# A change to a kernel

A Trainium2 kernel in Tile. Each change is traced through the code before it is run; then its result is given, and at the end why.

## The inputs

The reference program's inputs, by name, type and shape:

~~~text
x: float32 [4, 8, 512, 512]
L0_conv_Wq: float32 [512, 512]
L0_conv_bnq_g: float32 [512]
L0_conv_bnq_b: float32 [512]
L0_conv_bnq_m: float32 [512]
L0_conv_bnq_v: float32 [512]
L0_conv_Wk: float32 [512, 512]
L0_conv_bnk_g: float32 [512]
L0_conv_bnk_b: float32 [512]
L0_conv_bnk_m: float32 [512]
L0_conv_bnk_v: float32 [512]
L0_conv_Wv: float32 [512, 512]
L0_conv_bnv_g: float32 [512]
L0_conv_bnv_b: float32 [512]
L0_conv_bnv_m: float32 [512]
L0_conv_bnv_v: float32 [512]
L0_conv_Wp: float32 [512, 512]
L0_conv_bnp_g: float32 [512]
L0_conv_bnp_b: float32 [512]
L0_conv_bnp_m: float32 [512]
L0_conv_bnp_v: float32 [512]
L0_conv_bias_table: float32 [1023, 8]
L0_conv_gate_scale: float32 [512]
L0_conv_gate_shift: float32 [512]
L1_conv_w: float32 [8, 1, 13, 13]
L2_conv_weight: float32 [8, 8, 3, 3]
L2_conv_bias: float32 [8]
L3_conv_weight: float32 [8, 8, 3, 3]
L3_conv_bias: float32 [8]
~~~

## The kernel

This version passes the check below. Parts that the changes do not touch are left out, as marked.

~~~python
import math
from contextlib import ExitStack
import numpy as np
import concourse.bass as bass
import concourse.tile as tile
from concourse import bass_isa, mybir
from concourse._compat import with_exitstack
from concourse.masks import make_identity
F32 = mybir.dt.float32
BF16 = mybir.dt.bfloat16
F16 = mybir.dt.float16
F32R = mybir.dt.float32r
AF = mybir.ActivationFunctionType
ALU = mybir.AluOpType
AX = mybir.AxisListType
PSUM = bass.MemoryType.PSUM
P = 128
T, B, N, D, H = 4, 8, 512, 512, 8
DH = D // H
NC = N // P
G = 4
PAIR = B // G
EPS = 1e-5
MAX_Q = 127.0
ROUND = 12582912.0
K1, R1 = 13, 6
PH, NV = 4, D // 4
W1_IN, W1_OUT = 28, 16
W1_N = N // W1_OUT
X1_R, X1_U = N + 2 * R1, (D + 2 * R1) // PH
SHIFTS = 4
K1_P, M1 = W1_IN * PH, W1_OUT * PH
# ... lines 33 to 36 left out
BN = [f"L0_conv_bn{n}_{s}" for n in "qkvp" for s in "gbmv"]
COLS = BN + ["L0_conv_gate_scale", "L0_conv_gate_shift"]
# ... lines 39 to 46 left out
    same = (group[:, None] == group[None, :]).astype(np.float32)
# ... lines 48 to 54 left out
    c128 = np.concatenate(
        [block, same, ind, mask2.reshape(P, -1), eye.reshape(P, -1)], 1
    )
# ... lines 58 to 62 left out
def network(ctx: ExitStack, tc: tile.TileContext, i: dict, out: bass.AP):
    nc = tc.nc
    x_in = i["x"]
    x1d = [[tc.dram_tile([X1_R, PH * X1_U], F32, name=f"x1_{t}_{b}") for b in range(B)] for t in range(T)]
    x2d = [tc.dram_tile([B * N, D], F32, name=f"x2_{t}") for t in range(T)]
    const = ctx.enter_context(tc.tile_pool(name="const", bufs=1))
    small = ctx.enter_context(tc.tile_pool(name="small", bufs=2))
    n_c = i["c128"].shape[1] - SHIFTS * M1
    c128 = const.tile([P, n_c], F32, name="c128")
    nc.sync.dma_start(c128, i["c128"][:, :n_c])
    at = 0
    def part(n):
        nonlocal at
        at += n
        return c128[:, at - n : at]
    block, same, ind = part(P), part(P), part(G)
    mask2 = part(W2_N * 2)
    ident = const.tile([P, P], F32, name="ident")
    make_identity(nc, ident)
    n_half = PAIR * N * 2
    avg = const.tile([P, P], F32, name="avg")
    nc.vector.memset(avg, 1.0 / n_half)
    avg_quarter = const.tile([P, P], F32, name="avg_quarter")
    nc.vector.memset(avg_quarter, 0.5 / n_half)
    avg_same = const.tile([P, P], F32, name="avg_same")
    nc.vector.tensor_scalar_mul(avg_same, same, 1.0 / n_half)
    neg_half = const.tile([P, 4 * G], F32, name="neg_half")
    nc.vector.memset(neg_half, -0.5)
    def group_stats(stats, n_groups, n, mask, weights, psum, name, n_each=D // 2):
        mean, m2 = stats[:, :, :, 1], stats[:, :, :, 2]
        gs = [P, n_groups]
        buf = small.tile([P, n_groups, n], F32, tag="gbuf", name=f"gbuf_{name}")
        part_sum = small.tile(gs, F32, tag="gsum", name=f"gsum_{name}")
        m = small.tile(gs, F32, tag="gmean", name=f"gmean_{name}")
        r = small.tile(gs, F32, tag="grstd", name=f"grstd_{name}")
        masks = mask.unsqueeze(1).to_broadcast([P, n_groups, n]) if mask is not None else None
        def over_partitions(src):
            nc.vector.tensor_reduce(part_sum, src, AX.X, ALU.add)
            ps = psum.tile(gs, F32, tag="misc", name=f"gps_{name}")
            nc.tensor.matmul(ps, lhsT=weights, rhs=part_sum, start=True, stop=True)
            return ps
        if mask is None:
            nc.vector.tensor_copy(m, over_partitions(mean))
        else:
            nc.vector.tensor_mul(buf, mean, masks)
            nc.vector.tensor_copy(m, over_partitions(buf))
        nc.vector.tensor_sub(buf, mean, m.unsqueeze(2).to_broadcast([P, n_groups, n]))
        nc.vector.tensor_mul(buf, buf, buf)
        nc.vector.scalar_tensor_tensor(
            buf, m2, 1.0 / n_each, buf, op0=ALU.mult, op1=ALU.add
        )
        if mask is not None:
            nc.vector.tensor_mul(buf, buf, masks)
        nc.vector.tensor_scalar_add(r, over_partitions(buf), EPS)
        nc.gpsimd.tensor_tensor(r, r, neg_half[:, :n_groups], op=ALU.pow)
        return m, r
    st1 = [const.tile([P, T, PAIR, NC, 2, 6], F32, name=f"st1_{g}") for g in range(G)]
    band1d = tc.dram_tile([K1_P, B * SHIFTS * M1], F32, name="band1d")
    with ExitStack() as s:
        layer0(s, tc, i, x_in, x1d, ident, block, avg, group_stats, st1, band1d)
    late = ctx.enter_context(tc.tile_pool(name="late", bufs=1))
    st2 = late.tile([P, T, B, W1_N // 2 // N_PS1, 6], F32, name="st2")
    hi = late.tile([P, T, B], F32, name="hi")
    lo = late.tile([P, T, B], F32, name="lo")
# ... lines 127 to 132 left out
def layer0(s, tc, i, x_in, x1d, ident, block, avg, group_stats, st1, band1d):
    nc = tc.nc
    half_scale = 0.5 / math.sqrt(D)
    ps_mm = s.enter_context(tc.tile_pool(name="ps_mm", bufs=2, space=PSUM))
    ps_b = s.enter_context(tc.tile_pool(name="ps_b", bufs=2, space=PSUM))
    ps_1 = s.enter_context(tc.tile_pool(name="ps_1", bufs=1, space=PSUM))
    wpool = s.enter_context(tc.tile_pool(name="w0", bufs=1))
    wT = {}
    for n in "vkq":
        wT[n] = wpool.tile([P, NC, D], F32, name=f"w_{n}")
        nc.scalar.dma_start(wT[n], i[f"wT_{n}"].rearrange("(c p) e -> p c e", p=P))
    cols = wpool.tile([P, len(COLS), NC], F32, name="cols")
    nc.scalar.dma_start(cols.rearrange("p a b -> p (a b)"), i["cols"])
    wpT = [wpool.tile([P, NC, D], F32R, name=f"wp_{j}") for j in range(2)]
    toep = [wpool.tile([P, H, NC * P + N - P], BF16, name=f"toep_{j}") for j in range(3)]
    c_twice = {n: wpool.tile([P, D], F32, name=f"c2_{n}") for n in "vkp"}
    a_half = wpool.tile([P, 4, NC], F32, name="a_half")
    c_half = wpool.tile([P, 4, NC], F32, name="c_half")
    with ExitStack() as s1:
        bands1(s1, tc, i, band1d, ps_mm)
    with tc.tile_pool(name="prep", bufs=2) as prep:
        def split(dst, src, n):
            rest = prep.tile([P, n], F32, tag="rest", name="rest")
            nc.scalar.copy(dst[0], src)
            nc.vector.tensor_sub(rest, src, dst[0])
            nc.scalar.copy(dst[1], rest)
            nc.vector.tensor_sub(rest, rest, dst[1])
            nc.scalar.copy(dst[2], rest)
        bn = cols[:, :16, :].rearrange("p (n s) c -> p n s c", s=4)
        neg_half = prep.tile([P, 4, NC], F32, name="nh0", bufs=1)
        nc.vector.memset(neg_half, -0.5)
        nc.vector.tensor_scalar_add(a_half, bn[:, :, 3, :], EPS)
        nc.gpsimd.tensor_tensor(a_half, a_half, neg_half, op=ALU.pow)
        nc.vector.tensor_mul(a_half, a_half, bn[:, :, 0, :])
        wp32 = prep.tile([P, NC, D], F32, name="wp32", bufs=1)
        nc.scalar.dma_start(wp32, i["wT_p"].rearrange("(c p) e -> p c e", p=P))
        gate_scale, gate_shift = cols[:, 16, :], cols[:, 17, :]
        shift = ps_1.tile([P, NC], F32, tag="misc", name="shift")
        for e in range(NC):
            for k in range(NC):
                nc.tensor.matmul(
                    shift[:, e : e + 1],
                    lhsT=wp32[:, k, e * P : (e + 1) * P],
                    rhs=gate_shift[:, k : k + 1],
                    start=k == 0,
                    stop=k == NC - 1,
                )
        nc.vector.tensor_scalar_mul(c_half, bn[:, :, 2, :], -1.0)
        nc.vector.tensor_add(c_half[:, 3, :], c_half[:, 3, :], shift)
        nc.vector.tensor_mul(c_half, c_half, a_half)
        nc.vector.tensor_add(c_half, c_half, bn[:, :, 1, :])
        nc.vector.tensor_scalar_mul(c_half, c_half, 0.5)
        nc.vector.tensor_scalar_mul(a_half, a_half, 0.5)
        ones = prep.tile([P, P], F32, name="ones", bufs=1)
        nc.vector.memset(ones, 1.0)
        def along_free(cols):
            ps = ps_mm.tile([P, D], F32, tag="mm", name="ps_free")
            for c in range(NC):
                diag = prep.tile([P, P], F32, tag="diag", name="diag")
                nc.vector.tensor_scalar_mul(diag, ident, cols[:, c : c + 1])
                nc.tensor.matmul(
                    ps[:, c * P : (c + 1) * P], lhsT=ones, rhs=diag, start=True, stop=True
                )
            return ps
        def phases(x):
            return x.rearrange("p (v g) -> p g v", g=PH)
        for n in "vk":
            j = "qkvp".index(n)
            scale = along_free(a_half[:, j, :])
            for k in range(NC):
                nc.vector.tensor_mul(wT[n][:, k, :], wT[n][:, k, :], scale)
            nc.scalar.mul(c_twice[n], along_free(c_half[:, j, :]), 2.0)
        nc.scalar.mul(
            c_twice["p"].rearrange("p (g v) -> p g v", g=PH), phases(along_free(c_half[:, 3, :])), 2.0
        )
        scale = prep.tile([P, D], F32, name="scale_p", bufs=1)
        nc.scalar.copy(scale, along_free(a_half[:, 3, :]))
        for k in range(NC):
            wp = prep.tile([P, D], F32, tag="wp_k", name="wp_k")
            nc.vector.scalar_tensor_tensor(
                wp.rearrange("p (g v) -> p g v", g=PH), phases(wp32[:, k, :]),
                gate_scale[:, k : k + 1], phases(scale), op0=ALU.mult, op1=ALU.mult,
            )
            nc.scalar.copy(wpT[0][:, k, :], wp)
            nc.vector.tensor_sub(wp, wp, wpT[0][:, k, :].bitcast(F32))
            nc.scalar.copy(wpT[1][:, k, :], wp)
        n_u = toep[0].shape[2]
        table = i["table"]
        for h in range(H):
            hankel = prep.tile([P, n_u], F32, tag="hankel", name=f"hankel_{h}")
            nc.scalar.dma_start(
                hankel, bass.AP(table.tensor, h * (2 * N - 1), [[1, P], [1, n_u]])
            )
            split([w[:, h, :] for w in toep], hankel[:, ::-1], n_u)
    xp = s.enter_context(tc.tile_pool(name="x0", bufs=10))
    sp = s.enter_context(tc.tile_pool(name="s0", bufs=3))
    x1p = s.enter_context(tc.tile_pool(name="x1p", bufs=2))
    state = s.enter_context(tc.tile_pool(name="state", bufs=1))
    work = s.enter_context(tc.tile_pool(name="work", bufs=1))
    h_of = {n: state.tile([P, NC, N], F32, name=f"h_{n}") for n in "qkvop"}
    def load_stats(g, t, pair, stats):
        xt = x_in[t, g * PAIR + pair].rearrange("(c p) w -> p c w", p=P)
        for c in range(NC):
            xs = sp.tile([P, D], F32, tag="xs", name=f"xs_{g}_{t}_{pair}_{c}")
            nc.sync.dma_start(xs, xt[:, c, :])
            nc.vector.bn_stats(stats[:, t, pair, c, :], xs)
    def new_stats(g):
        return sp.tile([P, T, PAIR, NC, 6], F32, tag="st0", name=f"st0_{g}", bufs=2)
    def load_x(b, t):
        got = []
        for c in range(NC):
            xt = xp.tile([P, D], F32, tag="x", name=f"x_{b}_{t}_{c}")
            nc.sync.dma_start(xt, x_in[t, b, c * P : (c + 1) * P, :])
            got.append(xt)
        return got
    def fire(v, h, t, c_col, spikes):
        nc.vector.tensor_scalar(spikes, v, 1.0, None, op0=ALU.is_ge)
        if t < T - 1:
            nc.vector.scalar_tensor_tensor(v, v, 1.0, v, op0=ALU.is_lt, op1=ALU.mult)
            if c_col is None:
                nc.scalar.mul(h, v, 0.5)
            else:
                nc.scalar.activation(h, v, AF.Identity, bias=c_col, scale=0.5)
    def neuron_q(ps, c, t, spikes):
        a_col, c_col = a_half[:, 0, c : c + 1], c_half[:, 0, c : c + 1]
        h = h_of["q"][:, c, :]
        v = work.tile([P, N], F32, tag="v", name="v_q", bufs=3)
        if t == 0:
            nc.vector.tensor_scalar(v, ps, a_col, c_col, op0=ALU.mult, op1=ALU.add)
        else:
            nc.vector.scalar_tensor_tensor(v, ps, a_col, h, op0=ALU.mult, op1=ALU.add)
        fire(v, h, t, c_col, spikes)
    def potential(ps, n, c, t):
        before = c_twice[n] if t == 0 else h_of[n][:, c, :]
        v = work.tile([P, D], F32, tag="v", name=f"v_{n}", bufs=3)
        nc.vector.scalar_tensor_tensor(v, before, 0.5, ps, op0=ALU.mult, op1=ALU.add)
        return v
    def keep(v, n, c, t):
        if t < T - 1:
            h = h_of[n][:, c, :]
            nc.vector.scalar_tensor_tensor(h, v, 1.0, v, op0=ALU.is_lt, op1=ALU.mult)
            nc.gpsimd.tensor_add(h, h, c_twice[n])
    def transposed(xt, t, m, r):
        xn = []
        for k in range(NC):
            ps = ps_1.tile([P, N], F32, tag="xT", name="ps_xT", bufs=2)
            for c in range(NC):
                nc.tensor.transpose(
                    ps[:, c * P : (c + 1) * P], xt[c][:, k * P : (k + 1) * P], ident
                )
            xk = work.tile([P, N], F32, tag="xn", name="xn", bufs=4)
            nc.vector.tensor_scalar(
                xk, ps, m[:, t : t + 1], r[:, t : t + 1], op0=ALU.subtract, op1=ALU.mult
            )
            xn.append(xk)
        return xn
    def project_in(xn, t):
        got = {
            "q": work.tile([P, NC, N], F16, tag="q", name="q"),
            "k": work.tile([P, NC, D], BF16, tag="k", name="k"),
            "v": work.tile([P, NC, D], BF16, tag="vtok", name="vtok"),
        }
        for n in "vk":
            for c in range(NC):
                ps = ps_mm.tile([P, D], F32, tag="mm", name="ps_in")
                for k in range(NC):
                    nc.tensor.matmul(
                        ps, lhsT=xn[k][:, c * P : (c + 1) * P], rhs=wT[n][:, k, :],
                        start=k == 0, stop=k == NC - 1,
                    )
                v = potential(ps, n, c, t)
                nc.vector.tensor_scalar(got[n][:, c, :], v, 1.0, None, op0=ALU.is_ge)
                keep(v, n, c, t)
        for e in range(NC):
            ps = ps_mm.tile([P, N], F32, tag="mm", name="ps_in")
            for k in range(NC):
                nc.tensor.matmul(
                    ps, lhsT=wT["q"][:, k, e * P : (e + 1) * P], rhs=xn[k],
                    start=k == 0, stop=k == NC - 1,
                )
            neuron_q(ps, e, t, got["q"][:, e, :])
        return got
    def attend(got, t):
        q, k, v = got["q"], got["k"], got["v"]
        kv = ps_1.tile([P, NC, P], F32, tag="misc", name="ps_kv")
        for j in range(NC):
            cut = slice(j * P, (j + 1) * P)
            for c in range(NC):
                nc.tensor.matmul(
                    kv[:, j, :], lhsT=k[:, c, cut], rhs=v[:, c, cut],
                    start=c == 0, stop=c == NC - 1,
                )
        kvb = work.tile([P, NC, P], F16, tag="kvb", name="kvb")
        nc.vector.tensor_mul(kvb, kv, block.unsqueeze(1).to_broadcast([P, NC, P]))
        spikes = work.tile([P, NC, N], F32R, tag="so", name="so")
        for j in range(NC):
            pa = ps_1.tile([P, N], F32, tag="pa", name="ps_a")
            pb = ps_b.tile([P, N], F32, tag="pb", name="ps_b")
            nc.tensor.matmul(pa, lhsT=kvb[:, j, :], rhs=q[:, j, :], start=True, stop=True)
            for c in range(NC):
                u = P * (NC - 1 - c)
                for z in range(3):
                    for two in range(2):
                        h = 2 * j + two
                        nc.tensor.matmul(
                            pb[two * DH : (two + 1) * DH, :],
                            lhsT=v[:, c, h * DH : (h + 1) * DH],
                            rhs=toep[z][:, h, u : u + N],
                            start=c == 0 and z == 0,
                            stop=c == NC - 1 and z == 2,
                        )
            h = h_of["o"][:, j, :]
            w = work.tile([P, N], F32, tag="v", name="v_o", bufs=3)
            if t == 0:
                nc.scalar.mul(w, pa, half_scale)
            else:
                nc.vector.scalar_tensor_tensor(
                    w, pa, half_scale, h, op0=ALU.mult, op1=ALU.add
                )
            nc.vector.scalar_tensor_tensor(w, pb, 0.5, w, op0=ALU.mult, op1=ALU.add)
            fire(w, h, t, None, spikes[:, j, :])
        return spikes
    def project_out(so, xt, b, t):
        dst = x1d[t][b]
        last = D + 2 * R1 - 1
        for c in range(NC):
            ps = ps_mm.tile([P, D], F32, tag="mm", name="ps_out")
            for k in range(NC):
                for z in range(2):
                    nc.tensor.matmul(
                        ps, lhsT=so[:, k, c * P : (c + 1) * P], rhs=wpT[z][:, k, :],
                        start=k == 0 and z == 0, stop=k == NC - 1 and z == 1,
                    )
            v = potential(ps, "p", c, t)
            x1 = x1p.tile([P, PH, X1_U], F32, tag="x1", name=f"x1s_{b}_{t}_{c}")
            by_phase = xt[c].rearrange("p (v g) -> p g v", g=PH)
            for z in range(2):
                f, u = (2 * z + R1) % PH, (2 * z + R1) // PH
                own = x1[:, f : f + 2, u : u + NV]
                two = slice(2 * z, 2 * z + 2)
                nc.vector.scalar_tensor_tensor(
                    own, v.rearrange("p (g v) -> p g v", g=PH)[:, two, :], 1.0,
                    by_phase[:, two, :], op0=ALU.is_ge, op1=ALU.add,
                )
                nc.vector.bn_stats(st1[b // PAIR][:, t, b % PAIR, c, z, :], own)
            keep(v, "p", c, t)
            for f in range(PH):
                right = D + R1 + (f - R1 - D) % PH
                for first, end, mirror in ((f, R1, 2 * R1), (right, last + 1, 2 * (last - R1))):
                    n = len(range(first, end, PH))
                    u, fm, um = first // PH, (mirror - first) % PH, (mirror - first) // PH
                    nc.gpsimd.tensor_copy(
                        x1[:, f, u : u + n], x1[:, fm, um - n + 1 : um + 1][:, ::-1]
                    )
            flat = x1.rearrange("p f u -> p (f u)")
            at = R1 + c * P
            nc.gpsimd.dma_start(dst[at : at + P, :], flat)
            for n in range(R1):
                if c == 0:
                    nc.sync.dma_start(dst[n : n + 1, :], flat[R1 - n : R1 - n + 1, :])
                if c == NC - 1:
                    row = P - 1 - R1 + n
                    nc.sync.dma_start(dst[X1_R - 1 - n : X1_R - n, :], flat[row : row + 1, :])
    steps = [(b, t) for b in range(B) for t in range(T)]
    stats = new_stats(0)
    for t in range(T):
        for pair in range(PAIR):
            load_stats(0, t, pair, stats)
    xs = {0: load_x(*steps[0]), 1: load_x(*steps[1])}
    norm = group_stats(
        stats.rearrange("p t b c (h z) -> p t (b c h) z", z=3), T, PAIR * NC * 2, None, avg,
        ps_1, "x0",
    )
    got = project_in(transposed(xs[0], steps[0][1], *norm), steps[0][1])
    for n, (b, t) in enumerate(steps):
        g, in_group = divmod(n, PAIR * T)
        if g + 1 < G and in_group < PAIR * T - 1:
            if in_group == 0:
                stats = new_stats(g + 1)
                load_stats(g + 1, 0, 0, stats)
            load_stats(g + 1, *divmod(in_group + 1, PAIR), stats)
        if n + 2 < len(steps):
            xs[n + 2] = load_x(*steps[n + 2])
        if n + 1 < len(steps):
            if (n + 1) % (PAIR * T) == 0:
                norm = group_stats(
                    stats.rearrange("p t b c (h z) -> p t (b c h) z", z=3), T, PAIR * NC * 2,
                    None, avg, ps_1, f"x0_{g + 1}",
                )
            xn = transposed(xs[n + 1], steps[n + 1][1], *norm)
        so = attend(got, t)
        if n + 1 < len(steps):
            got = project_in(xn, steps[n + 1][1])
        project_out(so, xs.pop(n), b, t)
def bands1(s, tc, i, band1d, psum):
    nc = tc.nc
    pool = s.enter_context(tc.tile_pool(name="b1", bufs=1))
    c13 = pool.tile([K1, i["c13"].shape[1]], F32, name="c13")
    nc.scalar.dma_start(c13, i["c13"])
    w1 = pool.tile([K1, B, K1 + 2 * (PH - 1)], F32, name="w1")
    nc.vector.memset(w1, 0.0)
    taps = w1[:, :, PH - 1 : PH - 1 + K1]
    nc.scalar.dma_start(taps, i["w1"].rearrange("k (c d) -> k c d", c=B))
    band = pool.tile([K1_P, B, SHIFTS, M1], F32, name="band1")
    n_r = 4
    n_s = SHIFTS * PH
    c13 = c13.rearrange("k (f j) -> k f j", f=PH)
    for r0 in range(0, W1_OUT, n_r):
        ps = psum.tile([K1_P, n_r, B, n_s], F32, tag="mm", name="ps_band")
        for r in range(r0, r0 + n_r):
            at = (W1_OUT - 1 - r) * PH
            for f in range(PH):
                nc.tensor.matmul(
                    ps[:, r - r0, :, :].rearrange("p c z -> p (c z)"),
                    lhsT=c13[:, f, at : at + K1_P],
                    rhs=w1[:, :, f : f + n_s],
                    start=f == 0,
                    stop=f == PH - 1,
                )
        for z in range(SHIFTS):
            copy = nc.vector.tensor_copy if z % 2 else nc.scalar.copy
            copy(
                band[:, :, z, r0 * PH : (r0 + n_r) * PH].rearrange("p c (r o) -> p c r o", o=PH),
                ps[:, :, :, z * PH : (z + 1) * PH].rearrange("p r c o -> p c r o")[:, :, :, ::-1],
            )
    nc.scalar.dma_start(band1d, band.rearrange("p c s m -> p (c s m)"))
def layer1(s, tc, i, x1d, x2d, avg, group_stats, st1, st2, hi, lo, band1d):
    nc = tc.nc
    ps_c = s.enter_context(tc.tile_pool(name="ps_c", bufs=4, space=PSUM))
    ps_1 = s.enter_context(tc.tile_pool(name="ps_2", bufs=1, space=PSUM))
    xp = s.enter_context(tc.tile_pool(name="x1", bufs=3))
    op = s.enter_context(tc.tile_pool(name="o1", bufs=2))
    bp = s.enter_context(tc.tile_pool(name="bt1", bufs=2))
    row = PH * X1_U
    n_half = W1_N // 2
    wpool = s.enter_context(tc.tile_pool(name="w1", bufs=1))
    band = wpool.tile([K1_P, B, SHIFTS, M1], F32, name="band1")
    nc.scalar.dma_start(band.rearrange("p c s m -> p (c s m)"), band1d)
    eye = wpool.tile([K1_P, SHIFTS, M1], F32, name="eye")
# ... lines 472 to 475 left out
    taps = wpool.tile([K1, B, K1], F32, name="taps")
    nc.scalar.dma_start(taps, i["w1"].rearrange("k (c d) -> k c d", c=B))
    rows = wpool.tile([K1, B], F32, name="w1_rows")
    nc.vector.tensor_reduce(rows, taps, AX.X, ALU.add)
    ones = wpool.tile([K1, P], F32, name="ones")
    nc.vector.memset(ones, 1.0)
    ps = ps_1.tile([P, B], F32, tag="misc", name="ps_sum")
    nc.tensor.matmul(ps, lhsT=ones, rhs=rows, start=True, stop=True)
    w_sum = wpool.tile([P, B], F32, name="w_sum")
    nc.vector.tensor_copy(w_sum, ps)
    for g in range(G):
# ... lines 487 to 490 left out
        mr = bp.tile([P, T], F32, tag="mr", name=f"mr_{g}")
        nc.vector.tensor_mul(mr, m, r)
        for b in range(g * PAIR, (g + 1) * PAIR):
            off = bp.tile([P, T], F32, tag="off", name=f"off_{b}")
# ... lines 495 to 497 left out
            for t in range(T):
                src = x1d[t][b]
                xt = xp.tile([K1_P, W1_N, X1_U], F32, tag="x", name=f"x1_{b}_{t}")
# ... lines 501 to 509 left out
                bt = bp.tile([K1_P, SHIFTS, M1], F32, tag="bt", name=f"bt_{b}_{t}")
# ... lines 511 to 513 left out
                xo = op.tile([P, n_half // N_PS1, N_PS1 * NV], F32, tag="xo", name=f"xo1_{b}_{t}")
                for a in range(n_half // N_PS1):
                    ps = ps_c.tile([P, N_PS1 * NV], F32, tag="conv", name="ps_conv1")
# ... lines 517 to 546 left out
):
    nc = tc.nc
    ps_2 = s.enter_context(tc.tile_pool(name="ps_q", bufs=3, space=PSUM))
    ps_3 = s.enter_context(tc.tile_pool(name="ps_r", bufs=3, space=PSUM))
    ps_1 = s.enter_context(tc.tile_pool(name="ps_3", bufs=1, space=PSUM))
    wpool = s.enter_context(tc.tile_pool(name="w2", bufs=1))
    def col(name, n=1):
        return wpool.tile([P, n], F32, name=name)
    n_taps = 3 * B
    c24 = wpool.tile([n_taps, i["c24"].shape[1]], F32, name="c24")
    nc.scalar.dma_start(c24, i["c24"])
    w2 = wpool.tile([n_taps, n_taps], F32, name="w2t")
    nc.scalar.dma_start(w2, i["w2"])
    w3 = wpool.tile([n_taps, n_taps], F32, name="w3t")
# ... lines 561 to 564 left out
    def banded(w, dtype, name):
        band = wpool.tile([P, 3, P], dtype, name=name)
        ps = ps_1.tile([P, W2_ROWS, n_taps], F32, tag="misc", name=f"ps_{name}")
        for row in range(W2_ROWS):
# ... lines 569 to 578 left out
    wall = wpool.tile([P, n_taps * n_taps], F32, name="wall")
# ... lines 580 to 606 left out
    for name, src in (("m2", m), ("r2", r)):
        own = wpool.tile([P, T, G], F32, name=f"{name}_own")
# ... lines 609 to 618 left out
    x3p = s.enter_context(tc.tile_pool(name="x3", bufs=2))
    xp = s.enter_context(tc.tile_pool(name="x2", bufs=2))
    work = s.enter_context(tc.tile_pool(name="work2", bufs=2))
    n_at_once = 3
    groups = [range(k, min(k + n_at_once, W2_N - 1)) for k in range(0, W2_N - 1, n_at_once)]
    groups.append(range(W2_N - 1, W2_N))
    def conv(ps, band, x):
        for at, n, dx, g, v in (
            (0, PH, 1, 0, 1), (1, PH - 1, 0, 0, 1), (0, 1, 0, PH - 1, 0),
            (0, PH - 1, 2, 1, 1), (PH - 1, 1, 2, 0, 2),
        ):
            nc.tensor.matmul(
                ps[:, at * NV : (at + n) * NV], lhsT=band[:, dx, :],
                rhs=x[:, g : g + n, v : v + NV],
                start=dx == 1, stop=(dx, n) == (2, 1),
            )
    def edges(x, n):
        flat = x.rearrange("p n g v -> p n (g v)")
        first, last = (PH - 1) * (NV + 2), NV + 1
        nc.gpsimd.memset(flat[:, :n, last : first + 1 : first - last], 0.0)
    def layer2(t, x3, st3, ks):
        n = len(ks)
        xt = xp.tile([P, n_at_once, D], F32, tag="x", name=f"x2_{t}_{ks[0]}")[:, :n, :]
        src = x2d[t]
# ... lines 643 to 649 left out
        y = work.tile([P, n_at_once, D], F32, tag="y", name="y2", bufs=1)[:, :n, :]
# ... lines 651 to 655 left out
        xq = work.tile([P, n_at_once, PH, NV + 2], BF16, tag="xq", name="xq")
# ... lines 657 to 661 left out
        for j, k in enumerate(ks):
            ps = ps_2.tile([P, D], F32, tag="conv2", name="ps_conv2")
# ... lines 664 to 669 left out
    def halos(x3):
        last = W2_N - 1
        nc.sync.dma_start(x3[0:B, 1:last, :], x3[W2_STEP * B : (W2_STEP + 1) * B, 0 : last - 1, :])
        nc.sync.dma_start(x3[P - B : P, 0 : last - 1, :], x3[B : 2 * B, 1:last, :])
        row = W2_VALID[last][0]
        nc.sync.dma_start(x3[P - B : P, last - 1, :], x3[row * B : (row + 1) * B, last, :])
    def layer3(t, x3, m3, r3, k):
        xn = work.tile([P, 1, PH, NV + 2], F32, tag="xn3", name="xn3", bufs=3)
# ... lines 678 to 682 left out
        ps = ps_3.tile([P, D], F32, tag="conv3", name="ps_conv3")
        conv(ps, band3, xn[:, 0, :, :])
        o = work.tile([P, D], F32, tag="o3", name="o3", bufs=3)
# ... lines 686 to 690 left out
        row = W2_START[k]
# ... lines 692 to 694 left out
    before = None
    for t in range(T + 1):
        x3 = st3 = None
        if t < T:
            x3 = x3p.tile([P, W2_N, D], F32, tag="x3", name=f"x3_{t}")
            st3 = work.tile([P, W2_N, 6], F32, tag="st3", name=f"st3_{t}")
# ... lines 701 to 713 left out
        before = (x3, st3)
def kernel(**inputs):
# ... lines 716 to 718 left out
    c128, c13, c24 = shape_constants()
    taps = (2, 1, 3, 0)
    arrays = {
# ... lines 722 to 728 left out
        "b2": np.tile(a["L2_conv_bias"], W2_ROWS)[:, None],
        "b3": np.tile(a["L3_conv_bias"], W2_ROWS)[:, None],
# ... lines 731 to 736 left out
    aps = {
        k: nc.dram_tensor(f"in_{k}", v.shape, F32, kind="ExternalInput").ap()
        for k, v in arrays.items()
    }
    out = nc.dram_tensor("out_0", (T, B, N, D), F32, kind="ExternalOutput").ap()
    with tile.TileContext(nc) as tc:
        network(tc, aps, out)
    got = run_bass_kernel_spmd(nc, [{f"in_{k}": v for k, v in arrays.items()}], core_ids=[0])
    return got.results[0]["out_0"]
~~~

## The check

Each version is built for the chip and then run in the instruction-level simulator with its race detector on. The run must end, and the outputs must be finite and agree with the reference within bounds. A version can fail by a data race, a semaphore race, a deadlock, NaN or inf, wrong values, a read of memory that it has not written, or a refusal by the build. The simulator fills memory that was never written with NaN and refuses most reads of bytes that still belong to an earlier tile. Tile gives a tile its slot at its first write; tiles of one tag take their slots in the order in which the code first writes them, while other ready work may be reordered; a deadlock over slots is found when the kernel is built.

## Change 1, to the kernel above

~~~diff
--- before.py
+++ after.py
@@ -69,7 +69,7 @@
     small = ctx.enter_context(tc.tile_pool(name="small", bufs=2))
     n_c = i["c128"].shape[1] - SHIFTS * M1
     c128 = const.tile([P, n_c], F32, name="c128")
-    nc.sync.dma_start(c128, i["c128"][:, :n_c])
+    nc.gpsimd.dma_start(c128, i["c128"][:, :n_c])
     at = 0
     def part(n):
         nonlocal at
@@ -137,35 +137,76 @@
     ps_b = s.enter_context(tc.tile_pool(name="ps_b", bufs=2, space=PSUM))
     ps_1 = s.enter_context(tc.tile_pool(name="ps_1", bufs=1, space=PSUM))
     wpool = s.enter_context(tc.tile_pool(name="w0", bufs=1))
-    wT = {}
-    for n in "vkq":
-        wT[n] = wpool.tile([P, NC, D], F32, name=f"w_{n}")
-        nc.scalar.dma_start(wT[n], i[f"wT_{n}"].rearrange("(c p) e -> p c e", p=P))
+    wT = {n: wpool.tile([P, NC, D], F32, name=f"w_{n}") for n in "vkq"}
     cols = wpool.tile([P, len(COLS), NC], F32, name="cols")
-    nc.scalar.dma_start(cols.rearrange("p a b -> p (a b)"), i["cols"])
     wpT = [wpool.tile([P, NC, D], F32R, name=f"wp_{j}") for j in range(2)]
     toep = [wpool.tile([P, H, NC * P + N - P], BF16, name=f"toep_{j}") for j in range(3)]
     c_twice = {n: wpool.tile([P, D], F32, name=f"c2_{n}") for n in "vkp"}
     a_half = wpool.tile([P, 4, NC], F32, name="a_half")
     c_half = wpool.tile([P, 4, NC], F32, name="c_half")
-    with ExitStack() as s1:
-        bands1(s1, tc, i, band1d, ps_mm)
-    with tc.tile_pool(name="prep", bufs=2) as prep:
-        def split(dst, src, n):
-            rest = prep.tile([P, n], F32, tag="rest", name="rest")
-            nc.scalar.copy(dst[0], src)
-            nc.vector.tensor_sub(rest, src, dst[0])
-            nc.scalar.copy(dst[1], rest)
-            nc.vector.tensor_sub(rest, rest, dst[1])
-            nc.scalar.copy(dst[2], rest)
-        bn = cols[:, :16, :].rearrange("p (n s) c -> p n s c", s=4)
-        neg_half = prep.tile([P, 4, NC], F32, name="nh0", bufs=1)
+    xp = s.enter_context(tc.tile_pool(name="x0", bufs=10))
+    small0 = s.enter_context(tc.tile_pool(name="s0", bufs=4))
+    x1p = s.enter_context(tc.tile_pool(name="x1p", bufs=2))
+    state = s.enter_context(tc.tile_pool(name="state", bufs=1))
+    work = s.enter_context(tc.tile_pool(name="work", bufs=1))
+    def load_weights(n):
+        nc.scalar.dma_start(wT[n], i[f"wT_{n}"].rearrange("(c p) e -> p c e", p=P))
+    nc.scalar.dma_start(cols.rearrange("p a b -> p (a b)"), i["cols"])
+    bn = cols[:, :16, :].rearrange("p (n s) c -> p n s c", s=4)
+    ones = wpool.tile([P, P], F32, name="ones")
+    nc.vector.memset(ones, 1.0)
+    def batch_norms():
+        neg_half = wpool.tile([P, 4, NC], F32, name="nh0")
         nc.vector.memset(neg_half, -0.5)
         nc.vector.tensor_scalar_add(a_half, bn[:, :, 3, :], EPS)
         nc.gpsimd.tensor_tensor(a_half, a_half, neg_half, op=ALU.pow)
         nc.vector.tensor_mul(a_half, a_half, bn[:, :, 0, :])
-        wp32 = prep.tile([P, NC, D], F32, name="wp32", bufs=1)
+        nc.vector.tensor_scalar_mul(a_half, a_half, 0.5)
+        c = c_half[:, :3, :]
+        nc.vector.scalar_tensor_tensor(
+            c, bn[:, :3, 2, :], -1.0, a_half[:, :3, :], op0=ALU.mult, op1=ALU.mult
+        )
+        nc.vector.scalar_tensor_tensor(
+            c, bn[:, :3, 1, :], 0.5, c, op0=ALU.mult, op1=ALU.add
+        )
+    def along_free(cols):
+        ps = ps_mm.tile([P, D], F32, tag="mm", name="ps_free")
+        for c in range(NC):
+            diag = work.tile([P, P], F32, tag="diag", name="diag", bufs=2)
+            nc.vector.tensor_scalar_mul(diag, ident, cols[:, c : c + 1])
+            nc.tensor.matmul(
+                ps[:, c * P : (c + 1) * P], lhsT=ones, rhs=diag, start=True, stop=True
+            )
+        return ps
+    def phases(x):
+        return x.rearrange("p (v g) -> p g v", g=PH)
+    def prepare_in(n):
+        j = "qkvp".index(n)
+        scale = along_free(a_half[:, j, :])
+        for k in range(NC):
+            nc.vector.tensor_mul(wT[n][:, k, :], wT[n][:, k, :], scale)
+        nc.scalar.mul(c_twice[n], along_free(c_half[:, j, :]), 2.0)
+    def prepare_bias():
+        n_u = toep[0].shape[2]
+        table = i["table"]
+        hankel = state.tile([P, 2, n_u], F32, tag="h_o", name="hankel")
+        rest = state.tile([P, 2, n_u], F32, tag="h_p", name="rest")
+        for h in range(H):
+            src, r = hankel[:, h % 2, :], rest[:, h % 2, :]
+            nc.scalar.dma_start(
+                src, bass.AP(table.tensor, h * (2 * N - 1), [[1, P], [1, n_u]])
+            )
+            dst = [w[:, h, :] for w in toep]
+            nc.scalar.copy(dst[0], src[:, ::-1])
+            nc.vector.tensor_sub(r, src[:, ::-1], dst[0])
+            nc.scalar.copy(dst[1], r)
+            nc.vector.tensor_sub(r, r, dst[1])
+            nc.scalar.copy(dst[2], r)
+    def load_out():
+        wp32 = work.tile([P, NC, D], F32, tag="so", name="wp32")
         nc.scalar.dma_start(wp32, i["wT_p"].rearrange("(c p) e -> p c e", p=P))
+        return wp32
+    def prepare_out(wp32):
         gate_scale, gate_shift = cols[:, 16, :], cols[:, 17, :]
         shift = ps_1.tile([P, NC], F32, tag="misc", name="shift")
         for e in range(NC):
@@ -177,38 +218,17 @@
                     start=k == 0,
                     stop=k == NC - 1,
                 )
-        nc.vector.tensor_scalar_mul(c_half, bn[:, :, 2, :], -1.0)
-        nc.vector.tensor_add(c_half[:, 3, :], c_half[:, 3, :], shift)
-        nc.vector.tensor_mul(c_half, c_half, a_half)
-        nc.vector.tensor_add(c_half, c_half, bn[:, :, 1, :])
-        nc.vector.tensor_scalar_mul(c_half, c_half, 0.5)
-        nc.vector.tensor_scalar_mul(a_half, a_half, 0.5)
-        ones = prep.tile([P, P], F32, name="ones", bufs=1)
-        nc.vector.memset(ones, 1.0)
-        def along_free(cols):
-            ps = ps_mm.tile([P, D], F32, tag="mm", name="ps_free")
-            for c in range(NC):
-                diag = prep.tile([P, P], F32, tag="diag", name="diag")
-                nc.vector.tensor_scalar_mul(diag, ident, cols[:, c : c + 1])
-                nc.tensor.matmul(
-                    ps[:, c * P : (c + 1) * P], lhsT=ones, rhs=diag, start=True, stop=True
-                )
-            return ps
-        def phases(x):
-            return x.rearrange("p (v g) -> p g v", g=PH)
-        for n in "vk":
-            j = "qkvp".index(n)
-            scale = along_free(a_half[:, j, :])
-            for k in range(NC):
-                nc.vector.tensor_mul(wT[n][:, k, :], wT[n][:, k, :], scale)
-            nc.scalar.mul(c_twice[n], along_free(c_half[:, j, :]), 2.0)
+        c = c_half[:, 3, :]
+        nc.vector.tensor_sub(c, shift, bn[:, 3, 2, :])
+        nc.vector.tensor_mul(c, c, a_half[:, 3, :])
+        nc.vector.scalar_tensor_tensor(c, bn[:, 3, 1, :], 0.5, c, op0=ALU.mult, op1=ALU.add)
         nc.scalar.mul(
-            c_twice["p"].rearrange("p (g v) -> p g v", g=PH), phases(along_free(c_half[:, 3, :])), 2.0
-        )
-        scale = prep.tile([P, D], F32, name="scale_p", bufs=1)
+            c_twice["p"].rearrange("p (g v) -> p g v", g=PH), phases(along_free(c)), 2.0
+        )
+        scale = work.tile([P, D], F32, tag="v", name="scale_p", bufs=3)
         nc.scalar.copy(scale, along_free(a_half[:, 3, :]))
         for k in range(NC):
-            wp = prep.tile([P, D], F32, tag="wp_k", name="wp_k")
+            wp = work.tile([P, D], F32, tag="v", name="wp_k", bufs=3)
             nc.vector.scalar_tensor_tensor(
                 wp.rearrange("p (g v) -> p g v", g=PH), phases(wp32[:, k, :]),
                 gate_scale[:, k : k + 1], phases(scale), op0=ALU.mult, op1=ALU.mult,
@@ -216,35 +236,23 @@
             nc.scalar.copy(wpT[0][:, k, :], wp)
             nc.vector.tensor_sub(wp, wp, wpT[0][:, k, :].bitcast(F32))
             nc.scalar.copy(wpT[1][:, k, :], wp)
-        n_u = toep[0].shape[2]
-        table = i["table"]
-        for h in range(H):
-            hankel = prep.tile([P, n_u], F32, tag="hankel", name=f"hankel_{h}")
-            nc.scalar.dma_start(
-                hankel, bass.AP(table.tensor, h * (2 * N - 1), [[1, P], [1, n_u]])
-            )
-            split([w[:, h, :] for w in toep], hankel[:, ::-1], n_u)
-    xp = s.enter_context(tc.tile_pool(name="x0", bufs=10))
-    sp = s.enter_context(tc.tile_pool(name="s0", bufs=3))
-    x1p = s.enter_context(tc.tile_pool(name="x1p", bufs=2))
-    state = s.enter_context(tc.tile_pool(name="state", bufs=1))
-    work = s.enter_context(tc.tile_pool(name="work", bufs=1))
-    h_of = {n: state.tile([P, NC, N], F32, name=f"h_{n}") for n in "qkvop"}
-    def load_stats(g, t, pair, stats):
-        xt = x_in[t, g * PAIR + pair].rearrange("(c p) w -> p c w", p=P)
-        for c in range(NC):
-            xs = sp.tile([P, D], F32, tag="xs", name=f"xs_{g}_{t}_{pair}_{c}")
-            nc.sync.dma_start(xs, xt[:, c, :])
-            nc.vector.bn_stats(stats[:, t, pair, c, :], xs)
-    def new_stats(g):
-        return sp.tile([P, T, PAIR, NC, 6], F32, tag="st0", name=f"st0_{g}", bufs=2)
-    def load_x(b, t):
+    def load_x(b, t, name):
         got = []
         for c in range(NC):
-            xt = xp.tile([P, D], F32, tag="x", name=f"x_{b}_{t}_{c}")
+            xt = xp.tile([P, D], F32, tag="x", name=f"{name}_{b}_{t}_{c}")
             nc.sync.dma_start(xt, x_in[t, b, c * P : (c + 1) * P, :])
             got.append(xt)
         return got
+    def count(xt, stats, pair):
+        for c in range(NC):
+            nc.vector.bn_stats(stats[:, pair, c, :], xt[c])
+    def norm_of(g, t, stats):
+        return group_stats(
+            stats.rearrange("p b c (h z) -> p (b c h) z", z=3).unsqueeze(1), 1, PAIR * NC * 2,
+            None, avg, ps_1, f"x0_{g}_{t}",
+        )
+    def new_stats(g, t):
+        return small0.tile([P, PAIR, NC, 6], F32, tag="st0", name=f"st0_{g}_{t}")
     def fire(v, h, t, c_col, spikes):
         nc.vector.tensor_scalar(spikes, v, 1.0, None, op0=ALU.is_ge)
         if t < T - 1:
@@ -272,46 +280,33 @@
             h = h_of[n][:, c, :]
             nc.vector.scalar_tensor_tensor(h, v, 1.0, v, op0=ALU.is_lt, op1=ALU.mult)
             nc.gpsimd.tensor_add(h, h, c_twice[n])
-    def transposed(xt, t, m, r):
-        xn = []
-        for k in range(NC):
-            ps = ps_1.tile([P, N], F32, tag="xT", name="ps_xT", bufs=2)
-            for c in range(NC):
-                nc.tensor.transpose(
-                    ps[:, c * P : (c + 1) * P], xt[c][:, k * P : (k + 1) * P], ident
-                )
-            xk = work.tile([P, N], F32, tag="xn", name="xn", bufs=4)
-            nc.vector.tensor_scalar(
-                xk, ps, m[:, t : t + 1], r[:, t : t + 1], op0=ALU.subtract, op1=ALU.mult
-            )
-            xn.append(xk)
-        return xn
-    def project_in(xn, t):
-        got = {
+    def transposed(xt, k, m, r):
+        ps = ps_1.tile([P, N], F32, tag="xT", name="ps_xT", bufs=2)
+        for c in range(NC):
+            nc.tensor.transpose(
+                ps[:, c * P : (c + 1) * P], xt[c][:, k * P : (k + 1) * P], ident
+            )
+        xk = work.tile([P, N], F32, tag="xn", name="xn", bufs=6)
+        nc.vector.tensor_scalar(xk, ps, m, r, op0=ALU.subtract, op1=ALU.mult)
+        return xk
+    def new_spikes():
+        return {
             "q": work.tile([P, NC, N], F16, tag="q", name="q"),
             "k": work.tile([P, NC, D], BF16, tag="k", name="k"),
             "v": work.tile([P, NC, D], BF16, tag="vtok", name="vtok"),
         }
-        for n in "vk":
-            for c in range(NC):
-                ps = ps_mm.tile([P, D], F32, tag="mm", name="ps_in")
-                for k in range(NC):
-                    nc.tensor.matmul(
-                        ps, lhsT=xn[k][:, c * P : (c + 1) * P], rhs=wT[n][:, k, :],
-                        start=k == 0, stop=k == NC - 1,
-                    )
-                v = potential(ps, n, c, t)
-                nc.vector.tensor_scalar(got[n][:, c, :], v, 1.0, None, op0=ALU.is_ge)
-                keep(v, n, c, t)
-        for e in range(NC):
-            ps = ps_mm.tile([P, N], F32, tag="mm", name="ps_in")
-            for k in range(NC):
-                nc.tensor.matmul(
-                    ps, lhsT=wT["q"][:, k, e * P : (e + 1) * P], rhs=xn[k],
-                    start=k == 0, stop=k == NC - 1,
-                )
-            neuron_q(ps, e, t, got["q"][:, e, :])
-        return got
+    def project_in(n, c, xn, got, t):
+        ps = ps_mm.tile([P, D], F32, tag="mm", name="ps_in")
+        cut = slice(c * P, (c + 1) * P)
+        for k in range(NC):
+            lhsT, rhs = (wT["q"][:, k, cut], xn[k]) if n == "q" else (xn[k][:, cut], wT[n][:, k, :])
+            nc.tensor.matmul(ps, lhsT=lhsT, rhs=rhs, start=k == 0, stop=k == NC - 1)
+        if n == "q":
+            neuron_q(ps, c, t, got["q"][:, c, :])
+        else:
+            v = potential(ps, n, c, t)
+            nc.vector.tensor_scalar(got[n][:, c, :], v, 1.0, None, op0=ALU.is_ge)
+            keep(v, n, c, t)
     def attend(got, t):
         q, k, v = got["q"], got["k"], got["v"]
         kv = ps_1.tile([P, NC, P], F32, tag="misc", name="ps_kv")
@@ -328,7 +323,11 @@
         for j in range(NC):
             pa = ps_1.tile([P, N], F32, tag="pa", name="ps_a")
             pb = ps_b.tile([P, N], F32, tag="pb", name="ps_b")
-            nc.tensor.matmul(pa, lhsT=kvb[:, j, :], rhs=q[:, j, :], start=True, stop=True)
+            for two in range(2):
+                out = slice(two * DH, (two + 1) * DH)
+                nc.tensor.matmul(
+                    pa[out, :], lhsT=kvb[:, j, out], rhs=q[:, j, :], start=True, stop=True
+                )
             for c in range(NC):
                 u = P * (NC - 1 - c)
                 for z in range(3):
@@ -352,88 +351,127 @@
             nc.vector.scalar_tensor_tensor(w, pb, 0.5, w, op0=ALU.mult, op1=ALU.add)
             fire(w, h, t, None, spikes[:, j, :])
         return spikes
-    def project_out(so, xt, b, t):
+    def project_out(so, c, xt, b, t):
         dst = x1d[t][b]
         last = D + 2 * R1 - 1
-        for c in range(NC):
-            ps = ps_mm.tile([P, D], F32, tag="mm", name="ps_out")
-            for k in range(NC):
-                for z in range(2):
-                    nc.tensor.matmul(
-                        ps, lhsT=so[:, k, c * P : (c + 1) * P], rhs=wpT[z][:, k, :],
-                        start=k == 0 and z == 0, stop=k == NC - 1 and z == 1,
-                    )
-            v = potential(ps, "p", c, t)
-            x1 = x1p.tile([P, PH, X1_U], F32, tag="x1", name=f"x1s_{b}_{t}_{c}")
-            by_phase = xt[c].rearrange("p (v g) -> p g v", g=PH)
+        ps = ps_mm.tile([P, D], F32, tag="mm", name="ps_out")
+        for k in range(NC):
             for z in range(2):
-                f, u = (2 * z + R1) % PH, (2 * z + R1) // PH
-                own = x1[:, f : f + 2, u : u + NV]
-                two = slice(2 * z, 2 * z + 2)
-                nc.vector.scalar_tensor_tensor(
-                    own, v.rearrange("p (g v) -> p g v", g=PH)[:, two, :], 1.0,
-                    by_phase[:, two, :], op0=ALU.is_ge, op1=ALU.add,
-                )
-                nc.vector.bn_stats(st1[b // PAIR][:, t, b % PAIR, c, z, :], own)
-            keep(v, "p", c, t)
-            for f in range(PH):
-                right = D + R1 + (f - R1 - D) % PH
-                for first, end, mirror in ((f, R1, 2 * R1), (right, last + 1, 2 * (last - R1))):
-                    n = len(range(first, end, PH))
-                    u, fm, um = first // PH, (mirror - first) % PH, (mirror - first) // PH
-                    nc.gpsimd.tensor_copy(
-                        x1[:, f, u : u + n], x1[:, fm, um - n + 1 : um + 1][:, ::-1]
-                    )
-            flat = x1.rearrange("p f u -> p (f u)")
-            at = R1 + c * P
-            nc.gpsimd.dma_start(dst[at : at + P, :], flat)
-            for n in range(R1):
-                if c == 0:
-                    nc.sync.dma_start(dst[n : n + 1, :], flat[R1 - n : R1 - n + 1, :])
-                if c == NC - 1:
-                    row = P - 1 - R1 + n
-                    nc.sync.dma_start(dst[X1_R - 1 - n : X1_R - n, :], flat[row : row + 1, :])
+                nc.tensor.matmul(
+                    ps, lhsT=so[:, k, c * P : (c + 1) * P], rhs=wpT[z][:, k, :],
+                    start=k == 0 and z == 0, stop=k == NC - 1 and z == 1,
+                )
+        v = potential(ps, "p", c, t)
+        x1 = x1p.tile([P, PH, X1_U], F32, tag="x1", name=f"x1s_{b}_{t}_{c}")
+        by_phase = xt.rearrange("p (v g) -> p g v", g=PH)
+        for z in range(2):
+            f, u = (2 * z + R1) % PH, (2 * z + R1) // PH
+            own = x1[:, f : f + 2, u : u + NV]
+            two = slice(2 * z, 2 * z + 2)
+            nc.vector.scalar_tensor_tensor(
+                own, v.rearrange("p (g v) -> p g v", g=PH)[:, two, :], 1.0,
+                by_phase[:, two, :], op0=ALU.is_ge, op1=ALU.add,
+            )
+            nc.vector.bn_stats(st1[b // PAIR][:, t, b % PAIR, c, z, :], own)
+        keep(v, "p", c, t)
+        for f in range(PH):
+            right = D + R1 + (f - R1 - D) % PH
+            for first, end, mirror in ((f, R1, 2 * R1), (right, last + 1, 2 * (last - R1))):
+                n = len(range(first, end, PH))
+                u, fm, um = first // PH, (mirror - first) % PH, (mirror - first) // PH
+                nc.gpsimd.tensor_copy(
+                    x1[:, f, u : u + n], x1[:, fm, um - n + 1 : um + 1][:, ::-1]
+                )
+        flat = x1.rearrange("p f u -> p (f u)")
+        at = R1 + c * P
+        nc.gpsimd.dma_start(dst[at : at + P, :], flat)
+        for n in range(R1):
+            if c == 0:
+                nc.sync.dma_start(dst[n : n + 1, :], flat[R1 - n : R1 - n + 1, :])
+            if c == NC - 1:
+                row = P - 1 - R1 + n
+                nc.sync.dma_start(dst[X1_R - 1 - n : X1_R - n, :], flat[row : row + 1, :])
     steps = [(b, t) for b in range(B) for t in range(T)]
-    stats = new_stats(0)
-    for t in range(T):
-        for pair in range(PAIR):
-            load_stats(0, t, pair, stats)
-    xs = {0: load_x(*steps[0]), 1: load_x(*steps[1])}
-    norm = group_stats(
-        stats.rearrange("p t b c (h z) -> p t (b c h) z", z=3), T, PAIR * NC * 2, None, avg,
-        ps_1, "x0",
-    )
-    got = project_in(transposed(xs[0], steps[0][1], *norm), steps[0][1])
-    for n, (b, t) in enumerate(steps):
-        g, in_group = divmod(n, PAIR * T)
-        if g + 1 < G and in_group < PAIR * T - 1:
-            if in_group == 0:
-                stats = new_stats(g + 1)
-                load_stats(g + 1, 0, 0, stats)
-            load_stats(g + 1, *divmod(in_group + 1, PAIR), stats)
-        if n + 2 < len(steps):
-            xs[n + 2] = load_x(*steps[n + 2])
-        if n + 1 < len(steps):
-            if (n + 1) % (PAIR * T) == 0:
-                norm = group_stats(
-                    stats.rearrange("p t b c (h z) -> p t (b c h) z", z=3), T, PAIR * NC * 2,
-                    None, avg, ps_1, f"x0_{g + 1}",
-                )
-            xn = transposed(xs[n + 1], steps[n + 1][1], *norm)
-        so = attend(got, t)
-        if n + 1 < len(steps):
-            got = project_in(xn, steps[n + 1][1])
-        project_out(so, xs.pop(n), b, t)
-def bands1(s, tc, i, band1d, psum):
+    last = len(steps) - 1
+    norms, xs, xns = {}, {}, {}
+    def statistics(g, t, pair, xt):
+        key = g, t
+        if pair == 0:
+            norms[key] = new_stats(g, t)
+        count(xt, norms[key], pair)
+        if pair == PAIR - 1:
+            norms[key] = norm_of(g, t, norms[key])
+    def transpose(n, k):
+        if n <= last:
+            b, t = steps[n]
+            xns.setdefault(n, []).append(transposed(xs[n], k, *norms[b // PAIR, t]))
+            if k == NC - 1:
+                del xs[n]
+    def load(n):
+        if n <= last:
+            xs[n] = load_x(*steps[n], "x")
+    load(0)
+    bands1(tc, i, band1d, ps_mm, work, state)
+    load_weights("v")
+    statistics(0, 0, 0, xs[0])
+    statistics(0, 0, 1, load_x(1, 0, "xs"))
+    batch_norms()
+    load_weights("k")
+    load_weights("q")
+    wp32 = load_out()
+    for k in range(NC):
+        transpose(0, k)
+    prepare_in("v")
+    prepare_in("k")
+    load(1)
+    statistics(0, 1, 0, xs[1])
+    statistics(0, 1, 1, load_x(1, 1, "xs"))
+    h_of = {n: state.tile([P, NC, N], F32, tag=f"h_{n}", name=f"h_{n}") for n in "vkq"}
+    for n in range(-1, last + 1):
+        b, t = steps[max(n, 0)]
+        if n >= 0:
+            so = attend(spikes, t)
+            residual = load_x(b, t, "xr")
+        if n + 1 <= last:
+            spikes = new_spikes()
+            g, j = divmod(n + 1, PAIR * T)
+            load(n + 2)
+            if g == 0 and 2 <= n + 2 < T:
+                statistics(0, n + 2, 0, xs[n + 2])
+                statistics(0, n + 2, 1, load_x(1, n + 2, "xs"))
+            if g + 1 < G:
+                t_next, pair = divmod(j, PAIR)
+                statistics(
+                    g + 1, t_next, pair, load_x((g + 1) * PAIR + pair, t_next, "xs")
+                )
+        for a, name in enumerate("vkq"):
+            for c in range(NC):
+                if n + 1 <= last:
+                    project_in(name, c, xns[n + 1], spikes, steps[n + 1][1])
+                if n >= 0 and a < 2 and c % 2:
+                    project_out(so, 2 * a + c // 2, residual[2 * a + c // 2], b, t)
+                if a == 2 and c % 2:
+                    transpose(n + 2, c // 2)
+        if n + 1 <= last:
+            del xns[n + 1]
+        for k in range(2, NC):
+            transpose(n + 2, k)
+        if n < 0:
+            prepare_bias()
+            prepare_out(wp32)
+            for name in "op":
+                h_of[name] = state.tile([P, NC, N], F32, tag=f"h_{name}", name=f"h_{name}")
+def bands1(tc, i, band1d, psum, work, state):
     nc = tc.nc
-    pool = s.enter_context(tc.tile_pool(name="b1", bufs=1))
-    c13 = pool.tile([K1, i["c13"].shape[1]], F32, name="c13")
+    n_w, n_c = K1 + 2 * (PH - 1), i["c13"].shape[1]
+    both = work.tile([K1, n_c + B * n_w], F32, tag="q", name="c13")
+    c13 = both[:, :n_c]
     nc.scalar.dma_start(c13, i["c13"])
-    w1 = pool.tile([K1, B, K1 + 2 * (PH - 1)], F32, name="w1")
+    w1 = both[:, n_c:].rearrange("k (c d) -> k c d", c=B)
     nc.vector.memset(w1, 0.0)
     taps = w1[:, :, PH - 1 : PH - 1 + K1]
     nc.scalar.dma_start(taps, i["w1"].rearrange("k (c d) -> k c d", c=B))
-    band = pool.tile([K1_P, B, SHIFTS, M1], F32, name="band1")
+    band = state.tile([K1_P, B, SHIFTS, M1], F32, tag="h_q", name="band1")
     n_r = 4
     n_s = SHIFTS * PH
     c13 = c13.rearrange("k (f j) -> k f j", f=PH)
~~~

### Trace

1. Inventory, in diff order.
- The `c128` load moves from the sync queue to gpsimd.
- `wT` tiles are created in a dict and loaded by `load_weights`; pools `x0`, `s0` (now `small0`, bufs=4), `x1p`, `state`, `work` open earlier; pool `prep` is gone.
- `batch_norms` and `prepare_in` rework `a_half` and `c_half`; `diag` joins `work` with 2 buffers.
- `prepare_bias` uses `state` tags `h_o` and `h_p`; `load_out` uses `work` tag `so`; `prepare_out` uses tag `v`.
- Statistics become one `[P, PAIR, NC, 6]` tile per (g, t); `norm_of` calls `group_stats` with `n_groups` = 1 for each (g, t).
- `transposed` handles one k at a time, with `xn` at 6 buffers; `project_in` and `project_out` handle one chunk each.
- `pa` is written by two 64-row matmuls.
- The step loop runs from -1 to `last`, and residuals are reloaded as `xr`.
- `bands1` borrows tags `q` (work) and `h_q` (state).

2. Do the borrowed slots fit? `h_q` needs 4·512·4 = 8192 B, and band1 needs 8·4·64·4 = 8192 B. `hankel` has n_u = 512+512-128 = 896, so 2·896·4 = 7168 B. `wp32` is 8192 B and `so` is 8192 B. For `c13`, the highest slice end is 60+112 = 172, so about 4·172+8·19 = 840 floats = 3360 B, against 4096 B for `q`. They fit. The growth in `work` (two more `xn`, two `diag`) is 5 KiB, while `xs` in `s0` gives back 6 KiB. PSUM banks: mm 2, pb 2, misc 1, xT 2, pa 1, a total of 8 as before.

3. Is the borrow order sound? Tag `h_q`: band1 is written, then stored to `band1d`, then step 0's `neuron_q` writes `h_q`. Tags `h_o` and `h_p`: `prepare_bias` runs at the end of n = -1, and `h_of["o"]` is first written in `attend` at n = 0. Tag `so`: `wp32` is last read in `prepare_out`, also at n = -1, before `attend` writes `so`. Every last reader of the earlier tile precedes the later tile's first write and does not depend on it.

4. Tag `v` in `prepare_out`: `scale_p` holds one of 3 slots, and four `wp_k` tiles rotate over the other two. Each `wp_k` ends with `nc.scalar.copy(wpT[1][:, k, :], wp)`. It advances.

5. Arithmetic: `c = -mean·a_half + 0.5·beta` with `a_half` already halved equals the old value. For p, `(shift - mean)·a_half + 0.5·beta` agrees too. `tensor_sub(c, shift, ...)` has a single PSUM input, which VectorE may take. `pa[out, :]` at partitions 0..63 and 64..127 covers separate quadrants, so each start clears only its own. `kvb` is block-masked per head of 64, but a 64-column lhsT still contracts over all 128 rows, so the values are equal.

6. Tag `xn`, 6 slots: step 0 takes 4; at n = -1, `transpose(1,0)` and `transpose(1,1)` take the other 2; `transpose(1,2)` and `(1,3)` follow after every `project_in` of step 0. At n = 0, `transpose(2,0)` needs the third tile of step 0, already released. This closes by itself, provided the `norms` are available.

7. Tag `x`, 10 slots: `load(1)` is called before the loop and again at n = -1. The second call replaces `xs[1]`; the first set is read only by `bn_stats`, so it is released. At n = 0, `xr` holds 4 and `xs[2]` holds 4, leaving 2 for the `xs` loads, each freed by its `bn_stats`. Wasteful, with no wrong value.

8. Tag `st0`, bufs=4: at n = 0, (0,2) and (1,0) are open while (0,0) and (0,1) are done. Fine.

9. Where do the results of `norm_of` live? `group_stats` is not in the diff: `m = small.tile(gs, F32, tag="gmean", ...)` and `r = small.tile(gs, F32, tag="grstd", ...)`, from `small = ... tile_pool(name="small", bufs=2)`. So each tag has 2 slots. Formerly one `m` of `[P, T]` covered a whole group, and two slots meant two groups. Now one `m` of `[P, 1]` covers one (g, t). Question: how many must be alive together?

10. Steps are `(b, t) for b ... for t`: 0 = (0,0), 1 = (0,1), 2 = (0,2), 3 = (0,3), 4 = (1,0), 5 = (1,1). `transpose(n, k)` reads `norms[b // PAIR, t]` with PAIR = 2, so steps 0 and 4 both read `norms[0,0]`, and steps 1 and 5 both read `norms[0,1]`.

11. First writes of `gmean`, in order: (0,0) before the loop takes one slot; (0,1) before the loop takes the other. At n = -1 group 1 only gets pair 0, so no norm. At n = 0, `statistics(0, 2, 1, ...)` calls `norm_of(0, 2)`: the third `gmean`, which needs a slot.

12. Who frees a slot? Releases depend on all accessors. `m(0,0)` is last read by `transpose(4, 3)`, which the loop writes at n = 2; `m(0,1)` by `transpose(5, 3)` at n = 3. Neither has been released at n = 0.

13. Can `transpose(4, ·)` be moved ahead of `norm_of(0, 2)`? Its output is `xk` in tag `xn`, and tiles of one tag are first written in code order: the `xk` tiles of step 2 come first. Those are written by `tensor_scalar(xk, ps, m, r, ...)` with `m, r = norms[0,2]`, that is, by a reader of the tile that is waiting. So `m(0,2)` waits for `transpose(4)`, which waits for `transpose(2)`, which waits for `m(0,2)`. The cycle has no way out. `grstd` has the same cycle. It depends on no timing.

14. Does a line widen the pool? `small0` is another pool and holds only `st0`. `group_stats` takes its tiles from `small`, whose line lies in unchanged printed code between the two early hunks. The left-out lines of `network` come either before or after these definitions and do not change the calls in `layer0`.

15. Remaining places: `ones` and `nh0` are written before their reads; `h_of["o"]` and `h_of["p"]` enter the dict before n = 0 uses them; `wT` is loaded before `prepare_in`; `steps[max(n, 0)]` guards n = -1. Nothing earlier is found.

16. Weighing: operands, space and values hold as far as the printed lines go. The slot cycle on `gmean`/`grstd` is certain on every schedule and would be met while slots are assigned. The forecast is a deadlock, found when the kernel is built.

Verdict before the run: it deadlocks (chance of passing: 4 in 100).

### Result

The version deadlocked.

~~~text
DeadlockException: Deadlock detected!
Tile gmean_x0_0_2_928 (needed by I-933, InstTensorCopy from kernel.py::105) is waiting for a slot of tag 'gmean' of pool 'small' (bufs=2); all of that tag's slots are held by gmean_x0_0_0_281, gmean_x0_0_1_424.
Tile x_0_3_2_1409 (needed by I-1410, InstDMACopy from kernel.py::243) is waiting for a slot of tag 'x' of pool 'x0' (bufs=10); all of that tag's slots are held by x_0_2_0_901, x_0_2_1_903, x_0_2_2_905, x_0_2_3_907, x_0_3_0_1405, x_0_3_1_1407, xr_0_1_0_1394, xr_0_1_1_1396, xr_0_1_2_1398, xr_0_1_3_1400.
Tile ps_xT_1224 (needed by I-1225, InstMatmult from kernel.py::286) is waiting for a slot of tag 'xT' of pool 'ps_1' (bufs=2); all of that tag's slots are held by ps_xT_1190, ps_xT_1217.
Tile ps_b_1327 (needed by I-1330, InstMatmult from kernel.py::336) is waiting for a slot of tag 'pb' of pool 'ps_b' (bufs=2); all of that tag's slots are held by ps_b_1259, ps_b_1293.
If the tiles on a line above must be live at the same time, raise bufs= for their tag or give some of them another tag.
  line 780, in kernel: with tile.TileContext(nc) as tc:
~~~

## Trying a fix

Steps 11 to 13 found this fault. The message's `gmean_x0_0_2` waits on 2 slots held by `gmean_x0_0_0` and `gmean_x0_0_1`. The per-(g, t) results need six slots: at n = 2, (0,0) to (0,3), (1,0) and (1,1) are live, and n = 10 repeats that count. `grstd` needs the same.

~~~diff
--- before.py
+++ after.py
@@ -94,6 +94,6 @@
         buf = small.tile([P, n_groups, n], F32, tag="gbuf", name=f"gbuf_{name}")
         part_sum = small.tile(gs, F32, tag="gsum", name=f"gsum_{name}")
-        m = small.tile(gs, F32, tag="gmean", name=f"gmean_{name}")
-        r = small.tile(gs, F32, tag="grstd", name=f"grstd_{name}")
+        m = small.tile(gs, F32, tag="gmean", name=f"gmean_{name}", bufs=6)
+        r = small.tile(gs, F32, tag="grstd", name=f"grstd_{name}", bufs=6)
         masks = mask.unsqueeze(1).to_broadcast([P, n_groups, n]) if mask is not None else None
         def over_partitions(src):
~~~

With six slots, the seventh result, (1,2) at n = 4, takes the slot that `transpose(4, 3)` freed at n = 2, so code order has no cycle. The waits on `x`, `xT` and `pb` should clear: `xr` and `x` hold 8 of 10, and `xn` closes at 6. The added slots cost at most about 512 bytes per partition, less than the change gave back. What remains is a hidden fault in the wide rewrite, in values or order, never yet run. Chance of passing: 88 in 100.

The patched version passed the check.

The run confirms that the deadlock is gone and that nothing it hid fails the check; the patched version was not run on a chip. The patch cures the fault and gives up no part of the change. "need six slots" counts live tiles in code order; five may suffice, unrun. The `grstd` line was not tested alone. All callers of `group_stats` get the slots; a `[P, T]` tile per group is another place to mend.

## Why change 1 failed

The rule that decides the case is stated with the check: a tile gets its slot at its first write, and tiles of one tag are first written in code order. A slot is never freed when all of that tag's slots are held by tiles whose last readers cannot run until the waiting tile has been written. Here those readers are the transposes of steps 4 and 5, whose `xn` tiles come after those of step 2, and step 2 reads the waiting tile. In the first kernel one `[P, T]` tile served a whole group, so two slots sufficed.

On a chip. The build stops while the instructions are being ordered, so no program exists and nothing reaches a chip.

The trace in hindsight. Steps 9 to 13 decided it, and the message bears them out. The run of the patched version agrees: with more slots for both tags the version passes.

One small false step, 14: "whose line lies in unchanged printed code between the two early hunks". The `small = ...` line is a context line inside the first hunk; it is the `group_stats` lines, which take tiles from it, that lie between the hunks. The conclusion stands.

Step 14 also judges left-out lines of `network` that are not printed; the message's `bufs=2` shows that this did no harm. The `grstd` cycle in step 13 is right by the code, but the message does not list it: the first write of `r` needs `buf`, which needs the stuck `m`, so it never came to ask for a slot. The values of step 5 could not be checked in the failing version, which was never simulated; the patched version keeps those lines and passes.

To carry over. When a change splits one result tile into several smaller ones, recount how many are live at once from first write to last reader, and compare that with the `bufs` of the shared helper's pool, even if the helper is outside the diff. Fewer slots than that need not deadlock: the next write only waits, unless a reader that must free a slot depends on the waiting tile.
